# A change to a kernel

A Trainium2 kernel in raw Bass for eight cores. Each change is traced through the code before it is run; then its result is given, and at the end why.

## The inputs

From the reference program:

~~~python
kernel_name = 'mk_seq_preln_d1_jaxref_2048_41bc7e'
def setup_inputs(seed: int = 0):
    np.random.seed(seed)
    _w = jnp.asarray
    def _L0_attn_setup():
        import jax, jax.numpy as jnp
        import numpy as np
        B, S, DIM = (2, 2048, 2048)
        H, HD = (16, 128)
        WIN = 512
        ROPE_BASE = 10000.0
        INIT_STD = 0.02
        def _rope(x, cos, sin):
            x1 = x[..., 0::2]
            x2 = x[..., 1::2]
            c = cos[None, None]
            s = sin[None, None]
            r1 = x1 * c - x2 * s
            r2 = x1 * s + x2 * c
            return jnp.stack([r1, r2], axis=-1).reshape(x.shape)
        key = jax.random.key(seed)
        ks = jax.random.split(key, 5)
        x = jax.random.normal(ks[0], (B, S, DIM), dtype=jnp.float32)
        Wq = jax.random.normal(ks[1], (DIM, DIM), dtype=jnp.float32) * INIT_STD
        Wk = jax.random.normal(ks[2], (DIM, DIM), dtype=jnp.float32) * INIT_STD
        Wv = jax.random.normal(ks[3], (DIM, DIM), dtype=jnp.float32) * INIT_STD
        Wo = jax.random.normal(ks[4], (DIM, DIM), dtype=jnp.float32) * INIT_STD
        return {'x': x, 'Wq': Wq, 'Wk': Wk, 'Wv': Wv, 'Wo': Wo}
    _L0_attn_in = _L0_attn_setup()
    def _L0_ffn_setup():
        import jax, jax.numpy as jnp
        import numpy as np
        key = jax.random.key(seed)
        k1, k2, k3, k4, k5 = jax.random.split(key, 5)
        B, L, H, N = (2, 2048, 2048, 8192)
        x = jax.random.normal(k1, (B, L, H), dtype=jnp.float32)
        W0 = jax.random.normal(k2, (N, H), dtype=jnp.float32) * (1.0 / np.sqrt(H))
        bias0 = jax.random.normal(k3, (N,), dtype=jnp.float32) * 0.02
        W1 = jax.random.normal(k4, (H, N), dtype=jnp.float32) * (1.0 / np.sqrt(N))
        bias1 = jax.random.normal(k5, (H,), dtype=jnp.float32) * 0.02
        return {'x': x, 'W0': W0, 'bias0': bias0, 'W1': W1, 'bias1': bias1}
    _L0_ffn_in = _L0_ffn_setup()
    _d = {
        "L0_attn_x": _L0_attn_in["x"],
        "L0_attn_Wq": _L0_attn_in["Wq"],
        "L0_attn_Wk": _L0_attn_in["Wk"],
        "L0_attn_Wv": _L0_attn_in["Wv"],
        "L0_attn_Wo": _L0_attn_in["Wo"],
        "L0_ffn_W0": _L0_ffn_in["W0"],
        "L0_ffn_bias0": _L0_ffn_in["bias0"],
        "L0_ffn_W1": _L0_ffn_in["W1"],
        "L0_ffn_bias1": _L0_ffn_in["bias1"],
    }
    _x0 = _d["L0_attn_x"]
    _d["L0_attn_x"] = jax.random.normal(jax.random.fold_in(jax.random.key(seed), 1), (2, 8192, 2048), dtype=_x0.dtype)
    del _x0
    return _d
~~~

## The kernel

This version passes the check below. Parts that the changes do not touch are left out, as marked.

~~~python
import numpy as np
import ml_dtypes
from contextlib import ExitStack
import concourse.bass as bass
import concourse.mybir as mybir
from concourse.bass_utils import run_bass_kernel_spmd
F32 = mybir.dt.float32
BF16 = mybir.dt.bfloat16
AF = mybir.ActivationFunctionType
OP = mybir.AluOpType
BF = ml_dtypes.bfloat16
B, S, D, H, HD, WIN = 2, 8192, 2048, 16, 128, 512
TOWN = 2048
CTX = TOWN + WIN
DFF = 8192
SCALE = float(HD) ** -0.5
NEGM = -1.0e9
EPS = 1e-5
NU = 8
NT1 = CTX // 128
NT2 = TOWN // 128
NPROJ = 28 * NU
NITEM = NPROJ + 4 * NT2
NSTEP = 32 * NU
NGRP = NSTEP // 4
WR1 = 8
WR2 = 5
NKC, NVC, NQC = 6, 6, 4
KB = 1024
def proj_items():
    items = []
    for u in range(NU):
        for b in range(5):
            items += [("K", u, b, 0), ("K", u, b, 1), ("V", u, b, 0), ("V", u, b, 1)]
            if b:
                items += [("Q", u, b, 0), ("Q", u, b, 1)]
    for t in range(NT2):
        items += [("Y", t, fc, 0) for fc in range(4)]
    return items
ITEMS = proj_items()
ITEM_AT = {it: k for k, it in enumerate(ITEMS)}
LAST_OF_BLOCK = {(u, b): max(k for k, it in enumerate(ITEMS[:NPROJ]) if it[1:3] == (u, b))
                 for u in range(NU) for b in range(5)}
ROPES = [k for k, it in enumerate(ITEMS) if it[0] in "KQ"]
ROPE_NO = {k: r for r, k in enumerate(ROPES)}
VS = [k for k, it in enumerate(ITEMS) if it[0] == "V"]
V_NO = {k: r for r, k in enumerate(VS)}
DREL = [k for k, it in enumerate(ITEMS) if it[0] != "V"]
DREL_NO = {k: r for r, k in enumerate(DREL)}
def step_of(i):
    u, r = divmod(i, 32)
    qb, r = divmod(r, 8)
    hh, qc = divmod(r, 4)
    return u, qb, hh, qc
def last_step(u, qb):
    return (u * 4 + qb) * 8 + 7
def step_slot(i):
    u, r = divmod(i, 32)
    if u == 0:
        pos = 23 + r * 23 / 32
    elif u == 1:
        pos = 46 + r * 6 / 8
    else:
        pos = 28 * u + 14 + r * 7 / 8
    return int(4 * pos)
def ln_slot(t):
    b, j = divmod(t, 4)
    return (2, 6, 10, 13)[j] if b == 1 else 16 + 24 * (b - 2) + 6 * j + 1
def plan():
    at = {}
    for i in range(NSTEP):
        h = step_slot(i)
        assert h not in at
        at[h] = i
    for d in range(4):
        at[step_slot(NSTEP - 1) + 4 * (d + 1)] = NSTEP + d
    lns = {ln_slot(t): t for t in range(4, NT1)}
    lds = {ln_slot(t) + 2: t for t in range(4, NT1)}
    ev = [("X", t) for t in range(4)] + [("TB", 0), ("TB", 1), ("LS", 0)]
    for t in range(4):
        ev += [("LC", t), ("X", t + 4)]
        if t:
            ev.append(("LD", t - 1))
        ev += [("LS", t + 1), ("LT", t)]
    ev += [("LD", 3), ("LC", 4), ("X", 8), ("LS", 5)]
    blocks = {4 * LAST_OF_BLOCK[(u, b)] + 4: 5 * u + b for u in range(NU) for b in range(5)}
    turn = {}
    for h in range(4 * NITEM):
        k, q = divmod(h, 4)
        i = at.get(h)
        if q == 0 and k:
            ev.append(("RA", k - 1))
        if h in lds:
            ev.append(("LD", lds[h]))
        if i is not None:
            if i < NSTEP:
                ev.append(("S", i))
            if 1 <= i <= NSTEP:
                ev.append(("E", i - 1))
        if q == 0 and k >= 2 and ITEMS[k - 2][0] in "KQ":
            ev.append(("RD", k - 2))
        if q == 0 and k and ITEMS[k - 1][0] == "Y":
            ev.append(("RD", k - 1))
            if ITEMS[k - 1][2] == 3:
                ev.append(("LA", ITEMS[k - 1][1]))
        if i is not None:
            if i >= 7 and (i - 7) % 4 == 0:
                ev.append(("O", (i - 7) // 4))
            if 2 <= i <= NSTEP + 1:
                ev.append(("N", i - 2))
            if 3 <= i <= NSTEP + 2:
                turn[h + 1] = i - 3
        if h in lns:
            t = lns[h]
            ev.append(("LT", t))
            if t + 1 < NT1:
                ev.append(("LC", t + 1))
            if t + 2 < NT1:
                ev.append(("LS", t + 2))
            if t + 5 < NT1:
                ev.append(("X", t + 5))
            if t + 1 == NT1 - 1:
                ev.append(("MSK", 0))
        if h in blocks and blocks[h] + 2 < 5 * NU:
            ev.append(("TB", blocks[h] + 2))
        ev.append(("P", k, q))
        if h in turn:
            ev.append(("T", turn[h]))
        if ITEMS[k][0] == "Y" and q == 3:
            w = k - NPROJ
            if w % 4 == 1 and w >= 5:
                ev.append(("T2", (w - 5) // 4, 0))
            if w % 4 == 2 and w >= 6:
                ev.append(("T2", (w - 6) // 4, 1))
    ev += [("RD", NITEM - 1), ("LA", NT2 - 1), ("F1", 0, 0), ("T2", NT2 - 1, 0),
           ("F1", 0, 1), ("T2", NT2 - 1, 1)]
# ... lines 137 to 141 left out
PLAN = plan()
T_USE = {}
# ... lines 144 to 146 left out
def evicted(k):
    if ITEMS[k][0] == "V":
        return "sVev", V_NO[k] + 1
    return "sDrel", DREL_NO[k] + 1
def f2_order():
    order = [(t, n) for t in range(8) for n in range(8)]
    order += [(t, n) for n in range(8, 56) for t in range(8)]
    order += [(t, n) for t in range(8) for n in range(56, 64)]
    return order
F2_ORDER = f2_order()
def f2_piece_end(fc_no, q):
    if q >= 14:
        return "sF2", 8 * fc_no + 8
    return "sW1", 13 * fc_no + max(q, 1)
def ring2(j):
    half, r = divmod(j, 128)
    if r < 64:
        return half, "w0", r, 0
    return half, "w1", (r - 64) // 16, (r - 64) % 16
def ring2_end(j):
    half, kind, a, q = ring2(j)
    if kind == "w0":
        return "sF1", 64 * half + a + 1
    return f2_piece_end(4 * half + a, q)
def build_nc():
    nc = bass.Bass("TRN2", target_bir_lowering=False, dynamic_dma_scratch_size=16384)
    def dram_in(name, shape, dtype=F32):
        return nc.dram_tensor(name, shape, dtype, kind="ExternalInput").ap()
# ... lines 175 to 184 left out
    o_sp = nc.dram_tensor("o_sp", [4, 128, 8192], BF16, kind="Internal").ap()
    y_sp = nc.dram_tensor("y_sp", [TOWN, D], F32, kind="Internal").ap()
    l2_sp = nc.dram_tensor("l2_sp", [2, 128, 8, 2048], BF16, kind="Internal").ap()
    out = nc.dram_tensor("out", [TOWN, D], F32, kind="ExternalOutput").ap()
    base = (nc.sbuf_base + 63) // 64 * 64
    def sb(name, cols, dtype, kb):
        return nc.alloc_sbuf_tensor_at(name, [128, cols], dtype, offset=base + int(kb * KB))
    ln1T = [sb(f"ln1T{b}", 8192, BF16, 16 * b) for b in range(5)]
    wr = [sb(f"wr{j}", 2048, BF16, 80 + 4 * j) for j in range(WR1)]
    kc = [sb(f"kc{j}", 1024, BF16, 112 + 2 * j) for j in range(NKC)]
# ... lines 195 to 204 left out
    tt2 = [sb(f"tt2{j}", 512, BF16, 186 + j) for j in range(2)]
    xb = [sb("xb0", D, F32, 188), sb("xb1", D, F32, 196),
          sb("xb2", D, F32, 144), sb("xb3", D, F32, 152)]
    lnb = [sb(f"lnb{j}", D, BF16, 160 + 4 * j) for j in range(2)]
    wo = [sb(f"wo{j}", 8192, BF16, 16 * j) for j in range(4)]
    oT = [sb("oT0", 8192, BF16, 188), sb("oT1", 8192, BF16, 64)]
    yt = [sb(f"yt{j}", D, F32, 80 + 8 * j) for j in range(3)]
    l2s = [sb(f"l2s{j}", D, BF16, 104 + 4 * j) for j in range(2)]
    ln2b = [sb(f"ln2b{j}", D, BF16, 172 + 4 * j) for j in range(2)]
    wf = [sb(f"wf{j}", 2048, BF16, 112 + 4 * j) for j in range(WR2)]
    l2T = sb("l2T", 8 * 2048, BF16, 140)
    g = [sb(f"g{n}", 1024, BF16, 2 * n if n < 56 else 188 + 2 * (n - 56)) for n in range(64)]
    b1t = sb("b1t", D, F32, 132)
    yb = [sb(f"yb{j}", 512, F32, 172 + 2 * j) for j in range(8)]
    idm = sb("idm_s", 128, BF16, 204)
    bias0 = sb("bias0_s", 64, F32, 204.25)
    eps_t = sb("eps_t", 1, F32, 204.5)
    stats = sb("stats", 48, F32, 204.5625)
    aggr = sb("aggr", 8, F32, 204.8125)
    nmean = sb("nmean", 4, F32, 204.875)
    rstdl = sb("rstdl", 4, F32, 204.9375)
    rstd = sb("rstd", 4, F32, 205)
    nmr = sb("nmr", 4, F32, 205.0625)
    mneg = sb("mneg", 8, F32, 205.125)
    sums = sb("sums", 8, F32, 205.1875)
    rec = sb("rec", 8, F32, 205.25)
    ctx = ExitStack()
    with ctx:
        e = ctx.enter_context
        psA = e(nc.psum_tensor("psA", [128, 1024], F32))
        psB = e(nc.psum_tensor("psB", [128, 1024], F32))
        psS = e(nc.psum_tensor("psS", [128, 1024], F32))
        psTO = e(nc.psum_tensor("psTO", [128, 1024], F32))
        wide = [psA, psB, psS, psTO]
        psS16 = psS.bitcast(BF16)
        psT16 = psTO.bitcast(BF16)
        def bank(n):
            return wide[n // 2][:, (n % 2) * 512:(n % 2) * 512 + 512]
        names = (["sIdm", "sB0", "sMsk", "sSt", "sAl", "sLn", "sLT", "sLda", "sLdb",
                  "sP", "sVev", "sDrel", "sE2", "sRp", "sKQ", "sS", "sMka", "sTtr", "sE", "sRec",
                  "sNrm", "sT", "sTc", "sO", "sOe", "sYa", "sYs", "sLa2", "sF1", "sGel",
                  "sF2", "sW1", "sFe", "sB1", "sBd", "sL2ld"]
                 + [f"sX{j}" for j in range(4)] + [f"sTab{j}" for j in range(2)]
                 + [f"sWr{j}" for j in range(WR1)] + [f"sWf{j}" for j in range(WR2)]
                 + [f"sWo{j}" for j in range(4)] + [f"sOst{j}" for j in range(2)]
                 + [f"sOT{j}" for j in range(2)] + [f"sXy{j}" for j in range(3)]
                 + [f"sYst{j}" for j in range(3)] + [f"sL2s{j}" for j in range(2)]
                 + [f"sYb{j}" for j in range(8)] + [f"sOut{j}" for j in range(8)])
        sem = {n: e(nc.semaphore(n)) for n in names}
        def chunk_end(u, b):
            return last_step(u, min(b, 3))
        with nc.Block() as blk:
            @blk.gpsimd
            def _(p):
                for j in range(6 * NU):
                    u, r = divmod(j, 6)
                    if 1 <= j <= 7:
                        p.wait_ge(sem["sSt"], (2, 3, 3, 5, 6, 14, 14)[j - 1])
                    if j >= WR1:
                        uo, ro = divmod(j - WR1, 6)
                        kind = ("K", "K", "V", "V", "Q", "Q")[ro]
                        which = (0, 1, 1, 1, 0, 1)[ro]
                        p.wait_ge(sem["sP"], ITEM_AT[(kind, uo, 4, which)] + 1)
                    p.dma_start(wr[j % WR1][:], wqkv[j, :, :]).then_inc(sem[f"sWr{j % WR1}"], 16)
                for fc in range(4):
                    p.wait_ge(sem["sP"], LAST_OF_BLOCK[(NU - 1, fc)] + 1)
                    for q in range(4):
                        p.dma_start(wo[fc][:, q * 2048:(q + 1) * 2048],
                                    wo_r[4 * fc + q, :, :]).then_inc(sem[f"sWo{fc}"], 16)
                p.wait_ge(sem["sO"], NGRP)
                for j in range(256):
                    half, kind, a, q = ring2(j)
                    if j >= WR2:
                        name, value = ring2_end(j - WR2)
                        p.wait_ge(sem[name], value)
                    src = w0_r[a, :, :] if kind == "w0" else w1_r[16 * a + q, :, :]
                    p.dma_start(wf[j % WR2][:], src).then_inc(sem[f"sWf{j % WR2}"], 16)
            @blk.sync
            def _(s):
                s.dma_start(idm[:], idm_in).then_inc(sem["sIdm"], 16)
                yload = [0]
                def ost_done(grp):
                    for j in range(2):
                        n = (grp - j) // 2 + 1
                        if n > 0:
                            s.wait_ge(sem[f"sOst{j}"], 16 * n)
                def load_yb(ei):
                    half, r = divmod(ei, 32)
                    fc, t = divmod(r, 8)
                    if ei >= 8:
                        s.wait_ge(sem[f"sOut{t}"], 16 * (ei // 8))
                    row = (half * 8 + t) * 128
                    s.dma_start(yb[t][:], y_sp[row:row + 128, fc * 512:(fc + 1) * 512]
                                ).then_inc(sem[f"sYb{t}"], 16)
                for ev in PLAN:
                    if ev[0] == "X":
                        t = ev[1]
                        if t >= 4:
                            s.wait_ge(sem["sLn"], t - 3)
                        s.dma_start(xb[t % 4][:], x_ctx[t * 128:(t + 1) * 128, :]
                                    ).then_inc(sem[f"sX{t % 4}"], 16)
                    elif ev[0] == "TB":
                        n = ev[1]
                        if n >= 2:
# ... lines 309 to 313 left out
                    elif ev[0] == "MSK":
                        s.wait_ge(sem["sLn"], NT1 - 1)
                        s.dma_start(msk[:], msk_in).then_inc(sem["sMsk"], 16)
                        s.dma_start(bias0[:], bias0_t).then_inc(sem["sB0"], 16)
                    elif ev[0] == "O":
                        gi = ev[1]
# ... lines 320 to 374 left out
                        s.wait_ge(sem["sTc"], T_USE[("T2", t, 1)] + 1)
                        s.dma_start(l2_sp[t // 8, :, t % 8, :], l2s[t % 2][:]
                                    ).then_inc(sem[f"sL2s{t % 2}"], 16)
                    elif ev[0] == "F1":
                        if ev[1:] == (0, 60):
                            s.wait_ge(sem["sTc"], len(T_USE))
                            for j in range(3):
                                s.wait_ge(sem[f"sYst{j}"], 16 * ((NT2 - 1 - j) // 3 + 1))
                            for ei in range(8):
                                load_yb(ei)
                    elif ev[0] == "F2":
                        half, fc = ev[1:]
                        if half == 0 and fc == 0:
                            s.wait_ge(sem["sL2s0"], 16 * 8)
                            s.wait_ge(sem["sL2s1"], 16 * 8)
                            s.wait_ge(sem["sF1"], 64)
                            s.dma_start(l2T[:].rearrange("p (t f) -> p t f", t=8), l2_sp[1, :, :, :]
                                        ).then_inc(sem["sL2ld"], 16)
                        for t in range(8):
                            ei = 32 * half + 8 * fc + t
                            row = (half * 8 + t) * 128
                            s.wait_ge(sem["sFe"], ei + 1)
                            s.dma_start(out[row:row + 128, fc * 512:(fc + 1) * 512],
                                        yb[t][:]).then_inc(sem[f"sOut{t}"], 16)
                        if 4 * half + fc < 7:
                            for t in range(8):
                                load_yb(32 * half + 8 * fc + 8 + t)
                for t in range(8):
                    s.wait_ge(sem[f"sOut{t}"], 16 * 8)
            @blk.tensor
            def _(tn):
                tn.wait_ge(sem["sIdm"], 16)
                for ev in PLAN:
                    if ev[0] == "LT":
                        t = ev[1]
                        tn.wait_ge(sem["sLn"], t + 1)
                        if t >= 2:
                            tn.wait_ge(sem["sLda"], t - 1)
                            tn.wait_ge(sem["sLdb"], t - 1)
                        pt = (psS16, psT16)[t % 2]
                        for ic in range(16):
                            ins = tn.transpose(pt[:, ic * 128:(ic + 1) * 128],
                                               lnb[t % 2][:, ic * 128:(ic + 1) * 128], idm[:])
                        ins.then_inc(sem["sLT"], 1)
                    elif ev[0] == "P":
                        k, q = ev[1:]
                        kind, u, b, x = ITEMS[k]
                        pb = bank(k % 4)
                        if q == 0:
                            if k >= 4:
                                name, value = evicted(k - 4)
                                tn.wait_ge(sem[name], value)
                            if kind in "KVQ":
                                if u == 0 and kind == "K" and x == 0:
                                    tn.wait_ge(sem["sLda"], 4 * (b + 1))
                                    tn.wait_ge(sem["sLdb"], 4 * (b + 1))
                                if (kind == "K" and b == 0) or (kind == "Q" and b == 1):
                                    j = 6 * u + x + (4 if kind == "Q" else 0)
                                    tn.wait_ge(sem[f"sWr{j % WR1}"], 16 * (j // WR1 + 1))
                                if kind == "V" and b == 0 and x == 0:
                                    for j in (6 * u + 2, 6 * u + 3):
                                        tn.wait_ge(sem[f"sWr{j % WR1}"], 16 * (j // WR1 + 1))
                            else:
                                if u == 0:
                                    tn.wait_ge(sem[f"sWo{b}"], 64)
                                if u % 4 == 0 and b == 0:
                                    tn.wait_ge(sem[f"sOT{(u // 4) % 2}"], 16 * (u // 8 + 1))
                        if kind in "KQ":
                            w = wr[(6 * u + x + (4 if kind == "Q" else 0)) % WR1]
                            for i in range(4 * q, 4 * q + 4):
                                ins = tn.matmul(pb, w[:, i * 128:(i + 1) * 128],
                                                ln1T[b][:, i * 512:(i + 1) * 512],
                                                start=(i == 0), stop=(i == 15))
                        elif kind == "V":
                            half, i0 = q // 2, q % 2 * 8
                            tt = 2 * x + half
                            pv = pb[:, half * 256:half * 256 + 256]
                            w = wr[(6 * u + 2 + i0 // 8) % WR1]
                            for i in range(i0, i0 + 8):
                                ins = tn.matmul(pv, ln1T[b][:, i * 512 + tt * 128:
                                                            i * 512 + (tt + 1) * 128],
                                                w[:, (i % 8) * 256:(i % 8 + 1) * 256],
                                                start=(i == 0), stop=(i == 15))
                        else:
                            ob = oT[(u // 4) % 2]
                            for h in range(4 * q, 4 * q + 4):
                                ins = tn.matmul(pb, ob[:, h * 512 + (u % 4) * 128:
                                                       h * 512 + (u % 4 + 1) * 128],
                                                wo[b][:, h * 512:(h + 1) * 512],
                                                start=(h == 0), stop=(h == 15))
                        if q == 3:
                            ins.then_inc(sem["sP"], 1)
                    elif ev[0] == "S":
                        i = ev[1]
                        u, qb, hh, qc = step_of(i)
                        if hh == 0 and qc == 0:
                            lastk = ITEM_AT[("Q", u, qb + 1, 1)]
                            tn.wait_ge(sem["sKQ"], ROPE_NO[lastk] + 1)
                        if i:
                            tn.wait_ge(sem["sTtr"], i)
                        else:
                            tn.wait_ge(sem["sLda"], NT1)
                            tn.wait_ge(sem["sLdb"], NT1)
                        qt = qc_[(4 * u + qb) % NQC][:, hh * 512 + qc * 128:hh * 512 + (qc + 1) * 128]
                        k0 = kc[(5 * u + qb) % NKC]
                        k1 = kc[(5 * u + qb + 1) % NKC]
                        n0 = 512 - qc * 128
                        cuts = sorted({0, n0, 512, 640})
                        for lo, hi in zip(cuts[:-1], cuts[1:]):
                            kt, c0 = (k0, hh * 512 + qc * 128) if lo < n0 else (k1, hh * 512 - n0)
                            ins = tn.matmul(psS[:, lo:hi], qt, kt[:, c0 + lo:c0 + hi],
                                            start=True, stop=True)
                        ins.then_inc(sem["sS"], 1)
                    elif ev[0] == "T":
                        i = ev[1]
                        n = T_USE[ev]
                        tn.wait_ge(sem["sNrm"], i + 1)
                        if n:
                            tn.wait_ge(sem["sTc"], n)
                        for j in range(5):
                            ins = tn.transpose(psT16[:, j * 128:(j + 1) * 128],
                                               pex[i % 4][:, j * 128:(j + 1) * 128], idm[:])
                        ins.then_inc(sem["sT"], 1)
                    elif ev[0] == "O":
                        gi = ev[1]
                        u, qb, hh, _q = step_of(4 * gi)
                        tn.wait_ge(sem["sTc"], T_USE[("T", 4 * gi + 3)] + 1)
                        tn.wait_ge(sem["sVev"], V_NO[ITEM_AT[("V", u, qb + 1, 1)]] + 1)
                        if gi:
                            tn.wait_ge(sem["sOe"], gi)
                        for n, jc in enumerate((3, 4, 0, 1, 2, 5, 6, 7)):
                            lo, hi = max(0, jc - 4), min(3, jc)
                            vt = vc[(5 * u + qb + jc // 4) % NVC][
                                :, (jc % 4) * 256 + hh * 128:(jc % 4) * 256 + (hh + 1) * 128]
                            off = lo * 640 + (jc - lo) * 128
                            cnt = hi - lo + 1
                            if cnt == 1:
                                src = pT[gi % 2][:, off:off + 128]
                            else:
                                src = pT[gi % 2][:, off:off + cnt * 512].rearrange(
                                    "p (q c) -> p q c", c=512)[:, :, 0:128]
# ... lines 516 to 529 left out
                    elif ev[0] == "F1":
# ... lines 531 to 540 left out
                        elif half == 1 and n < 2:
                            tn.wait_ge(sem["sFe"], 24 + 2 * n + 2)
                        else:
                            tn.wait_ge(sem["sGel"], 64 * half + n - 1)
                        lv = l2T[:].rearrange("p (t i c) -> p t i c", t=8, i=16)
# ... lines 546 to 549 left out
                                                lv[:, 4 * c:4 * c + 4, i, :],
                                                start=(i == 0), stop=(i == 15))
                        ins.then_inc(sem["sF1"], 1)
                    elif ev[0] == "F2":
                        half, fc = ev[1:]
                        fn = 4 * half + fc
                        j0 = 128 * half + 64 + 16 * fc
                        asked = set()
                        for t, n in F2_ORDER:
                            j = j0 + n // 4
                            if j not in asked:
                                asked.add(j)
                                tn.wait_ge(sem[f"sWf{j % WR2}"], 16 * (j // WR2 + 1))
                            if n == 0:
                                if fc:
                                    tn.wait_ge(sem["sFe"], 8 * fn - 8 + t + 1)
                                elif half == 0 and t >= 4:
                                    tn.wait_ge(sem["sGel"], 63 + (t - 4) // 2)
                                elif half == 1 and t >= 4:
                                    tn.wait_ge(sem["sGel"], 127 + (t - 4) // 2)
                                elif half == 1:
                                    tn.wait_ge(sem["sFe"], 28 + t + 1)
                            if fc == 0:
                                if t == 0 and 0 < n < 56:
                                    tn.wait_ge(sem["sGel"], 64 * half + n + 1)
                                elif t == 0:
                                    tn.wait_ge(sem["sGel"], 64 * half + n + 1)
                            bk = (t + 4) % 8 if half == 0 else t
                            ins = tn.matmul(bank(bk), g[n][:, t * 128:(t + 1) * 128],
                                            wf[j % WR2][:, (n % 4) * 512:(n % 4 + 1) * 512],
                                            start=(n == 0), stop=(n == 63))
                            if n == 63:
                                ins.then_inc(sem["sF2"], 1)
                            elif t == 7 and n % 4 == 3 and 7 <= n < 56:
                                ins.then_inc(sem["sW1"], 1)
            @blk.scalar
            def _(sc):
                al = [0]
                def rstd_chain(t, done, src, dst, free):
                    j = t % 4
                    sc.wait_ge(sem[done[0]], done[1])
                    sc.activation(rstdl[:, j:j + 1], aggr[:, 2 * j + 1:2 * j + 2], AF.Ln,
                                  bias=eps_t[:]).then_inc(sem["sAl"], 1)
                    al[0] += 1
                    sc.wait_ge(sem["sAl"], al[0])
                    sc.activation(rstd[:, j:j + 1], rstdl[:, j:j + 1], AF.Exp,
                                  scale=-0.5).then_inc(sem["sAl"], 1)
                    al[0] += 1
                    sc.wait_ge(sem["sAl"], al[0])
                    sc.activation(nmr[:, j:j + 1], nmean[:, j:j + 1], AF.Identity,
                                  scale=rstd[:, j:j + 1]).then_inc(sem["sAl"], 1)
                    al[0] += 1
                    sc.wait_ge(sem["sAl"], al[0])
                    if free is not None:
                        sc.wait_ge(sem[free[0]], free[1])
                    return sc.activation(dst[:], src[:], AF.Identity, scale=rstd[:, j:j + 1],
                                         bias=nmr[:, j:j + 1])
                for ev in PLAN:
                    if ev[0] == "LC":
                        t = ev[1]
                        ins = rstd_chain(t, ("sSt", t + 1), xb[t % 4], lnb[t % 2],
                                         ("sLT", t - 1) if t >= 2 else None)
                        ins.then_inc(sem["sLn"], 1)
                    elif ev[0] == "LD":
                        t = ev[1]
                        sc.wait_ge(sem["sLT"], t + 1)
                        dst = ln1T[t // 4][:].rearrange("p (i s) -> p i s", i=16)[
                            :, 8:16, (t % 4) * 128:(t % 4 + 1) * 128]
                        pt = (psS16, psT16)[t % 2]
                        sc.copy(dst, pt[:, 1024:2048].rearrange("p (i s) -> p i s", i=8)
                                ).then_inc(sem["sLdb"], 1)
                    elif ev[0] == "RA":
                        k = ev[1]
                        kind, u, b, x = ITEMS[k]
                        pb = bank(k % 4)
                        if kind == "Y":
                            continue
                        sc.wait_ge(sem["sP"], k + 1)
                        if kind in "KQ":
                            r = ROPE_NO[k]
                            if r >= 2:
                                sc.wait_ge(sem["sRp"], r - 1)
                            pr = wide[(k % 4) // 2]
                            c0 = (k % 2) * 512
                            sc.copy(e2[r % 2][0:64, :], pr[64:128, c0:c0 + 512])
                            sc.copy(e2[r % 2][64:128, :], pr[0:64, c0:c0 + 512]
                                    ).then_inc(sem["sE2"], 1)
                        else:
                            c = 5 * u + b
                            if c >= NVC:
                                uo, bo = divmod(c - NVC, 5)
                                sc.wait_ge(sem["sO"], chunk_end(uo, bo) // 4 + 1)
                            sc.copy(vc[c % NVC][:, x * 512:(x + 1) * 512], pb
                                    ).then_inc(sem["sVev"], 1)
                    elif ev[0] == "E":
                        i = ev[1]
                        sc.wait_ge(sem["sTtr"], i + 1)
                        if i >= 4:
                            sc.wait_ge(sem["sT"], T_USE[("T", i - 4)] + 1)
                        sc.activation(pex[i % 4][:], sneg[i % 2][:], AF.Exp,
                                      bias=mneg[:, i % 8:i % 8 + 1], scale=-1.0,
                                      accum_out=sums[:, i % 8:i % 8 + 1]
                                      ).then_inc(sem["sE"], 1)
                    elif ev[0] == "T":
                        i = ev[1]
                        gi, qc = divmod(i, 4)
                        if gi >= 2 and qc == 0:
                            sc.wait_ge(sem["sO"], gi - 1)
                        sc.wait_ge(sem["sT"], T_USE[ev] + 1)
                        sc.copy(pT[gi % 2][:, qc * 640:(qc + 1) * 640], psT16[:, 0:640]
                                ).then_inc(sem["sTc"], 1)
                    elif ev[0] == "O":
                        gi = ev[1]
                        sc.wait_ge(sem["sO"], gi + 1)
                        if gi >= 2:
                            sc.wait_ge(sem[f"sOst{gi % 2}"], 16 * (gi // 2))
                        sc.copy(ost[gi % 2][:], psTO[:, 512:1024]).then_inc(sem["sOe"], 1)
                    elif ev[0] == "LA":
                        t = ev[1]
                        free = ("sT", T_USE[("T2", t - 2, 1)] + 1) if t >= 2 else None
                        ins = rstd_chain(t, ("sYs", t + 1), yt[t % 3], ln2b[t % 2], free)
                        ins.then_inc(sem["sLa2"], 1)
                    elif ev[0] == "F1":
                        half, n = ev[1:]
                        if half == 0 and n == 0:
                            sc.wait_ge(sem["sB0"], 16)
                        if half == 0 and n == 40:
                            for j in range(3):
                                sc.wait_ge(sem[f"sYst{j}"], 16 * ((NT2 - 1 - j) // 3 + 1))
                            for j in range(2):
                                sc.wait_ge(sem[f"sL2s{j}"], 16 * 8)
                        sc.wait_ge(sem["sF1"], 64 * half + n + 1)
                        sc.activation(g[n][:], wide[2 * half + n % 2][:], AF.Gelu,
                                      bias=bias0[:, n:n + 1]).then_inc(sem["sGel"], 1)
            @blk.vector
            def _(v):
                v.memset(eps_t[:], EPS)
                nst = [0]
                for ev in PLAN:
                    if ev[0] == "LS":
                        t = ev[1]
                        j = t % 4
                        v.wait_ge(sem[f"sX{j}"], 16 * (t // 4 + 1))
                        so = (t % 2) * 24
                        for q in range(4):
                            ins = v.bn_stats(stats[:, so + 6 * q:so + 6 * q + 6],
                                             xb[j][:, q * 512:(q + 1) * 512])
                        ins.then_inc(sem["sRec"], 1)
                        nst[0] += 1
                        v.wait_ge(sem["sRec"], nst[0])
                        v.bn_aggr(aggr[:, 2 * j:2 * j + 2], stats[:, so:so + 24]
                                  ).then_inc(sem["sRec"], 1)
                        nst[0] += 1
                        v.wait_ge(sem["sRec"], nst[0])
                        v.tensor_scalar(nmean[:, j:j + 1], aggr[:, 2 * j:2 * j + 1], -1.0, None,
                                        OP.mult).then_inc(sem["sSt"], 1)
                    elif ev[0] == "LD":
                        t = ev[1]
                        v.wait_ge(sem["sLT"], t + 1)
                        dst = ln1T[t // 4][:].rearrange("p (i s) -> p i s", i=16)[
                            :, 0:8, (t % 4) * 128:(t % 4 + 1) * 128]
                        pt = (psS16, psT16)[t % 2]
                        v.tensor_copy(dst, pt[:, 0:1024].rearrange("p (i s) -> p i s", i=8)
                                      ).then_inc(sem["sLda"], 1)
                    elif ev[0] == "RD":
                        k = ev[1]
                        kind, u, b, x = ITEMS[k]
                        pb = bank(k % 4)
                        if kind in "KQ":
                            r = ROPE_NO[k]
                            n = 5 * u + b
                            v.wait_ge(sem[f"sTab{n % 2}"], 16 * (n // 2 + 1))
                            v.wait_ge(sem["sE2"], r + 1)
                            v.tensor_tensor(tt1[r % 2][:], pb, tab[n % 2][:, 0:512], OP.mult
                                            ).then_inc(sem["sDrel"], 1)
                            v.tensor_tensor(tt2[r % 2][:], e2[r % 2][:], tab[n % 2][:, 512:1024],
                                            OP.mult).then_inc(sem["sRp"], 1)
                            if kind == "K":
                                if n >= NKC:
                                    uo, bo = divmod(n - NKC, 5)
                                    v.wait_ge(sem["sS"], chunk_end(uo, bo) + 1)
                                dst = kc[n % NKC]
                            else:
                                cq = 4 * u + b - 1
                                if cq >= NQC:
                                    uo, bo = divmod(cq - NQC, 4)
                                    v.wait_ge(sem["sS"], last_step(uo, bo) + 1)
                                dst = qc_[cq % NQC]
                            v.wait_ge(sem["sRp"], r + 1)
                            v.tensor_tensor(dst[:, x * 512:(x + 1) * 512], tt1[r % 2][:],
                                            tt2[r % 2][:], OP.add).then_inc(sem["sKQ"], 1)
                        elif kind == "Y":
                            t, fc = u, b
                            j = t % 3
                            if fc == 0:
                                v.wait_ge(sem[f"sXy{j}"], 16 * (t // 3 + 1))
                            v.wait_ge(sem["sP"], k + 1)
                            yc = yt[j][:, fc * 512:(fc + 1) * 512]
                            v.tensor_tensor(yc, pb, yc, OP.add).then_inc(sem["sDrel"], 1)
                            v.wait_ge(sem["sDrel"], DREL_NO[k] + 1)
                            so = (t % 2) * 24
                            v.bn_stats(stats[:, so + 6 * fc:so + 6 * fc + 6], yc
                                       ).then_inc(sem["sYa"], 1)
# ... lines 753 to 763 left out
                    elif ev[0] == "S":
                        i = ev[1]
                        u, qb, hh, qc = step_of(i)
                        if i == 0:
                            v.wait_ge(sem["sMsk"], 16)
                            v.wait_ge(sem["sLn"], NT1)
                        if i >= 2:
                            v.wait_ge(sem["sE"], i - 1)
                        v.wait_ge(sem["sS"], i + 1)
                        if qb == 0:
                            slab = 640 * (qc + 1)
                            sc_, mk_ = psS[:, 0:640], msk[:, slab:slab + 640]
                        else:
                            sc_ = psS[:].rearrange("p (h c) -> p h c", h=2)[:, :, 0:128]
                            mk_ = msk[:, 0:1024].rearrange("p (h c) -> p h c", h=2)[:, :, 0:128]
# ... lines 779 to 799 left out
                    elif ev[0] == "F2":
# ... lines 801 to 808 left out
                        for t in range(8):
                            bk = (t + 4) % 8 if half == 0 else t
                            v.wait_ge(sem["sBd"], e0 + t + 1)
                            v.wait_ge(sem["sF2"], e0 + t + 1)
# ... lines 813 to 815 left out
def _host_prep(inputs):
# ... lines 817 to 828 left out
    def by_head(w):
        return w.T[:, perm].reshape(16, 128, H, HD).transpose(2, 1, 0, 3).reshape(NU, 2, 128, 2048)
# ... lines 831 to 845 left out
    def per_core_inputs(core):
# ... lines 847 to 849 left out
        if q == 0:
            xc = np.concatenate([np.zeros((WIN, D), np.float32), x[b, 0:TOWN]], axis=0)
        else:
            xc = x[b, r0: r0 + TOWN + WIN]
        xc = np.ascontiguousarray(xc)
# ... lines 855 to 865 left out
        for qc in range(4):
            m = std.copy()
            if q == 0:
                kpos = qc * 128 + np.arange(640)[None, :]
                m = np.where(kpos >= WIN, m, NEGM).astype(np.float32)
            slabs.append(m)
        msk = np.concatenate(slabs, axis=1).astype(BF)
        return dict(x_ctx=xc, wqkv=wqkv, wo_r=wo_r, w0_r=w0_r, w1_r=w1_r, bias0_t=bias0_t,
                    bias1_b=bias1_b, tab=tab, msk=np.ascontiguousarray(msk), idm=idm)
    return [per_core_inputs(c) for c in range(8)]
def kernel(**inputs):
    in_maps = _host_prep(inputs)
    nc = build_nc()
    res = run_bass_kernel_spmd(nc, in_maps, core_ids=list(range(8)))
    x = np.asarray(inputs["L0_attn_x"])
    full = np.empty((B, S, D), dtype=np.float32)
    for c in range(8):
        b, q = c // 4, c % 4
        full[b, q * TOWN:(q + 1) * TOWN, :] = res.results[c]["out"]
    return full
~~~

## The check

Each version is built for the chip and then run in the instruction-level simulator with its race detector on. The run must end, and the outputs must be finite and agree with the reference within bounds. A version can fail by a data race, a semaphore race, a deadlock, NaN or inf, wrong values, a read of memory that it has not written, or a refusal by the build. The simulator fills memory that was never written with NaN and refuses most reads of bytes that still belong to an earlier tile.

## Change 1, to the kernel above

~~~diff
--- before.py
+++ after.py
@@ -76,13 +76,11 @@
         at[step_slot(NSTEP - 1) + 4 * (d + 1)] = NSTEP + d
     lns = {ln_slot(t): t for t in range(4, NT1)}
     lds = {ln_slot(t) + 2: t for t in range(4, NT1)}
-    ev = [("X", t) for t in range(4)] + [("TB", 0), ("TB", 1), ("LS", 0)]
-    for t in range(4):
-        ev += [("LC", t), ("X", t + 4)]
-        if t:
-            ev.append(("LD", t - 1))
-        ev += [("LS", t + 1), ("LT", t)]
-    ev += [("LD", 3), ("LC", 4), ("X", 8), ("LS", 5)]
+    ev = [("X", t) for t in range(4)]
+    ev += [("LS", 0), ("LC", 0), ("X", 4), ("TB", 0), ("LS", 1), ("LT", 0), ("LC", 1), ("X", 5),
+           ("LS", 2), ("LT", 1), ("LD", 0), ("LC", 2), ("X", 6), ("LS", 3), ("LT", 2), ("LD", 1),
+           ("LC", 3), ("X", 7), ("LT", 3), ("LD", 2), ("LD", 3),
+           ("LS", 4), ("LC", 4), ("X", 8), ("TB", 1), ("LS", 5)]
     blocks = {4 * LAST_OF_BLOCK[(u, b)] + 4: 5 * u + b for u in range(NU) for b in range(5)}
     turn = {}
     for h in range(4 * NITEM):
@@ -240,7 +238,7 @@
         psT16 = psTO.bitcast(BF16)
         def bank(n):
             return wide[n // 2][:, (n % 2) * 512:(n % 2) * 512 + 512]
-        names = (["sIdm", "sB0", "sMsk", "sSt", "sAl", "sLn", "sLT", "sLda", "sLdb",
+        names = (["sIdm", "sEps", "sB0", "sMsk", "sSt", "sAl", "sLn", "sLT", "sLda", "sLdb",
                   "sP", "sVev", "sDrel", "sE2", "sRp", "sKQ", "sS", "sMka", "sTtr", "sE", "sRec",
                   "sNrm", "sT", "sTc", "sO", "sOe", "sYa", "sYs", "sLa2", "sF1", "sGel",
                   "sF2", "sW1", "sFe", "sB1", "sBd", "sL2ld"]
@@ -585,6 +583,8 @@
             @blk.scalar
             def _(sc):
                 al = [0]
+                sc.wait_ge(sem["sEps"], 1)
+                sc.activation(rstdl[:, 3:4], eps_t[:], AF.Ln, bias=eps_t[:])
                 def rstd_chain(t, done, src, dst, free):
                     j = t % 4
                     sc.wait_ge(sem[done[0]], done[1])
@@ -616,8 +616,9 @@
                         dst = ln1T[t // 4][:].rearrange("p (i s) -> p i s", i=16)[
                             :, 8:16, (t % 4) * 128:(t % 4 + 1) * 128]
                         pt = (psS16, psT16)[t % 2]
-                        sc.copy(dst, pt[:, 1024:2048].rearrange("p (i s) -> p i s", i=8)
-                                ).then_inc(sem["sLdb"], 1)
+                        if t >= 2:
+                            sc.copy(dst, pt[:, 1024:2048].rearrange("p (i s) -> p i s", i=8)
+                                    ).then_inc(sem["sLdb"], 1)
                     elif ev[0] == "RA":
                         k = ev[1]
                         kind, u, b, x = ITEMS[k]
@@ -683,7 +684,7 @@
                                       bias=bias0[:, n:n + 1]).then_inc(sem["sGel"], 1)
             @blk.vector
             def _(v):
-                v.memset(eps_t[:], EPS)
+                v.memset(eps_t[:], EPS).then_inc(sem["sEps"], 1)
                 nst = [0]
                 for ev in PLAN:
                     if ev[0] == "LS":
@@ -711,6 +712,11 @@
                         pt = (psS16, psT16)[t % 2]
                         v.tensor_copy(dst, pt[:, 0:1024].rearrange("p (i s) -> p i s", i=8)
                                       ).then_inc(sem["sLda"], 1)
+                        if t < 2:
+                            dst = ln1T[0][:].rearrange("p (i s) -> p i s", i=16)[
+                                :, 8:16, t * 128:(t + 1) * 128]
+                            v.tensor_copy(dst, pt[:, 1024:2048].rearrange("p (i s) -> p i s", i=8)
+                                          ).then_inc(sem["sLdb"], 1)
                     elif ev[0] == "RD":
                         k = ev[1]
                         kind, u, b, x = ITEMS[k]
~~~

### Trace

1. The hunks, in order.
- `plan()`: the prologue list is rewritten. Order of X, LS, LC, LT, LD and TB events; touches `xb`, `lnb`, `stats`, `aggr`, psS16, psT16 and the tables.
- `names`: adds `sEps`.
- Scalar prologue: a wait on `sEps`, then a Ln activation writing `rstdl[:, 3:4]` from `eps_t`.
- Scalar LD: the upper-half copy and its `sLdb` increment only for t >= 2.
- Vector prologue: the memset of `eps_t` increments `sEps`.
- Vector LD: for t < 2 a second `tensor_copy` of the upper half (elements 1024:2048 of `pt`) into `ln1T[0]` columns of blocks 8:16, with the `sLdb` increment.

2. The new `plan()` list, read per engine.
Sync: X0–X3, X4, TB0, X5, X6, X7, X8, TB1.
Tensor: LT0, LT1, LT2, LT3.
Vector: LS0, LS1, LS2, LD0, LS3, LD1, LD2, LD3, LS4, LS5.
Scalar: LC0, LC1, LC2, LD0 (now only a wait), LC2, in detail LC0, LC1, LD0, LC2, LD1, LC3, LD2, LD3, LC4.
The second list for scalar is the right one; the first named LC2 twice.

3. Does this order deadlock? LC0 needs `sSt` 1 from LS0, which needs X0. X4 needs `sLn` 1. LS1 needs X1, already issued. LT0 needs `sLn` 1; LT1 needs `sLn` 2. LD0 on vector needs `sLT` 1 and comes after LS2, whose X2 is issued. LC2 waits `("sLT", t - 1)`, value 1, given by LT0. LT2 needs `sLn` 3, `sLda` 1, `sLdb` 1, both from vector LD0. LC3 needs `sSt` 4 (LS3) and `sLT` 2. LT3 needs `sLn` 4, `sLda` 2, `sLdb` 2. LC4 needs LS4, which needs X4, and `sLT` 3. X8 needs `sLn` 5. No cycle appears. The TB branch's wait for n >= 2 is left out; TB0 and TB1 fall outside `if n >= 2`.

4. Do the moved LS events overwrite statistics still in use? LS4 writes `aggr` and `nmean` slot 0, last read by LC0. LS4 waits for the second load of `sX0`, X4 waits `sLn >= 1`, and LC0's chain orders its small reads before that through `sAl`. LS5 goes through X5 and `sLn >= 2` likewise. `stats` alternates by t % 2 on vector alone, and each `bn_aggr` is waited for through `sRec` before the slot is written two tiles later... the next tile's `sRec` wait covers it. Closed.

5. The warm-up activation: who writes `eps_t` before it reads? `v.memset(eps_t[:], EPS).then_inc(sem["sEps"], 1)` and `sc.wait_ge(sem["sEps"], 1)` bracket it, with a single increment on that semaphore. Ln of 2e-5 is finite. Its output column 3 is rewritten by LC3 on the same engine, whose FIFO is strict according to the Trainium skill's PSUM page, and the `sAl` waits of LC0 to LC2, passed before LC3, are on activations issued after the warm-up and so cover it. No reader sees column 3 before LC3 writes it.

6. Are the new vector copies legal and aimed right? `pt[:, 1024:2048]` is bf16 in PSUM, one 2 KiB bank, read only; the output is bf16 SBUF. For t = 0 and 1, `ln1T[0]` equals `ln1T[t // 4]`, and `t * 128` equals `(t % 4) * 128`. The bytes match those of the removed scalar copies. Two vector reads in sequence raise no bank question between engines; the data comes from LT t, guarded by `v.wait_ge(sem["sLT"], t + 1)` just above.

7. Now `sLdb`, formerly incremented by scalar alone in tile order. Increments are now: vector LD0b, vector LD1b, scalar LD2, scalar LD3, scalar LD4 and on. Waits: LT t waits `sLdb >= t - 1`, and the first K items wait `sLdb >= 4 * (b + 1)`.

8. LT2 waits `sLdb >= 1`. Could anything but LD0b satisfy it? Vector LD1b follows LD0b on its queue. Scalar LD2 waits `sc.wait_ge(sem["sLT"], t + 1)`, value 3, which LT2 itself produces. So only LD0b can satisfy it, and psS16 is free when LT2 writes. Closed.

9. LT3 waits `sLda >= 2` and `sLdb >= 2`, and writes psT16, which LD1 reads. The count of 2 is meant to be LD0b plus LD1b. Can scalar LD2 raise it instead? LD2 on scalar needs `sLT` 3, so LT2 complete, which required only LD0a and LD0b. It also follows LC3, which needs `sSt` 4 (LS3, placed before LD1 on vector) and `sLT` 2. None of these require vector LD1b. Scalar LD1 is now merely `sc.wait_ge(sem["sLT"], 2)`, which says LT1 wrote the data, not that vector read it.

10. Does the `sLda >= 2` wait close it? `sLda` 2 comes from LD1a, the first copy of LD1; LD1b is the next vector instruction after it. So the state `sLda` = 2 and `sLdb` = 2 (LD0b + scalar LD2) with LD1b outstanding is reachable. LT3 would then transpose into psT16[:, 1024:2048] while LD1b still has to read it. `sLn >= 4` comes from LC3, which gives no order over LD1b either.

11. Likely timing: after LS3 vector runs LD1a and LD1b, about 1 µs each, while scalar runs LC3's chain and a 2048-wide activation before LD2's copy. LD1b would usually land first, so values may come out right. The order, however, rests on duration alone: the wait at 2 can be satisfied by either increment from two engines with nothing between them.

12. Later waits: LT4 waits 3; LT3's acceptance being ambiguous, 3 is equally so among LD1b, LD2, LD3. The K item's wait for 4 needs all of the first four only if scalar LD4 cannot arrive early; LD4 comes after LT4, and its plan slot lies inside the projection loop. This adds nothing beyond step 9.

13. Weighing: the order, operands and new semaphore hold. The split of `sLdb` over vector and scalar leaves LT3's `sLdb >= 2` satisfiable by vector LD1b or scalar LD2, unordered with each other. That is a semaphore race on every schedule as the detector sees it; the PSUM overwrite of psT16's upper half is its possible consequence. The forecast is a semaphore race reported at the tensor engine's wait for tile 3, with a data race as the second most likely report.

Verdict before the run: it fails with a semaphore race (chance of passing: 5 in 100).

### Result

The version failed with a semaphore race.

~~~text
SemaphoreRace: PE (I-1525) waits for semaphore $109 sLdb >= 2, which can be met by DVE (I-23641) (incremented it to 2) and also by Activation (I-20684) (incremented it to 3): on hardware the wait may pass after either.
~~~

## Trying a fix

Steps 9 and 10 found it: PE's `sLdb >= 2` is LT3's wait; DVE's increment to 2 is tile 1's upper copy, Activation's to 3 is tile 2's. A repair can order the latter after the former; a scalar wait there covers every later scalar increment.

~~~diff
--- before.py
+++ after.py
@@ -618,4 +618,6 @@
                         pt = (psS16, psT16)[t % 2]
                         if t >= 2:
+                            if t == 2:
+                                sc.wait_ge(sem["sLdb"], 2)
                             sc.copy(dst, pt[:, 1024:2048].rearrange("p (i s) -> p i s", i=8)
                                     ).then_inc(sem["sLdb"], 1)
~~~

Before scalar's first `sLdb` increment, only the two vector copies can supply the count of 2, so LT3 must follow tile 1's upper read. Later counts come from scalar in tile order. The new wait risks a deadlock, but vector LD1 needs only `sLT >= 2` and LS3, neither of which needs scalar LD2. A second fault in the moved prologue or a left-out line remains possible, though the printed slot reuses are ordered. Chance of passing: 90 in 100.

The patched version passed the check.

The pass confirms that the added wait removes the report and causes no deadlock; the patched version was not run on a chip. The patch cures the fault: LT3's count now needs tile 1's second vector copy. It gives up the overlap of scalar's LD2 copy, which reads psS16, with that copy, which reads psT16. A separate semaphore for vector's upper copies would keep it. No other printed place needs mending.

## Why change 1 failed

A threshold on a count that two engines raise by 1 names one set of increments only if every increment that it does not count is ordered after all the counted ones or after the wait. Before the change, scalar alone incremented `sLdb`, in tile order.

A run on a chip could go wrong if LD1's second copy is late: LT3 may overwrite psT16's upper half while it is read, and the Trainium skill's PSUM page makes that same-bank overlap an error.

The trace in hindsight. Steps 8, 9 and 10 hold and decide the case.

Step 12 is false in "3 is equally so among LD1b, LD2, LD3". The event `("P", 0, 0)` at h = 0 makes tensor wait `sLdb >= 4` before LT4, placed at `ln_slot(4)` = 2, so the count is already 4 there. Step 2's doubled LC2 was corrected in place.

The microsecond figure in step 11 is an estimate. Step 13's second candidate, the overwrite of psT16, is excluded in the patched version, where `sLdb >= 2` can be met only by LD1's second copy. Step 3 left TB's unseen lines open; the pass shows no deadlock there. Step 7's list of waits leaves out `tn.wait_ge(sem["sLdb"], NT1)` in the first `S` event; it needs every increment, so it is not ambiguous.

To carry over. When part of a copy moves to another engine but keeps its semaphore, check for each threshold whether a later increment from the old engine can arrive before the moved one, and whether another wait orders them.
